# A change to a kernel

A Trainium2 kernel in raw Bass. Each change is traced through the code before it is run; then its result is given, and at the end why.

## The inputs

From the reference program:

~~~python
kernel_name = 'mk_adaln_d2_jaxref_r8_f9ac0c'
~~~

The reference program's inputs, by name, type and shape:

~~~text
L0_attn_J: float32 [4, 1024, 128]
L0_attn_W_Q: float32 [128, 128]
L0_attn_W_K: float32 [128, 128]
L0_attn_gamma: float32 [128]
L0_attn_beta: float32 [128]
L0_ffn_gate_w: float32 [8, 128]
L0_ffn_gate_b: float32 [8]
L0_ffn_w1: float32 [8, 128, 512]
L0_ffn_b1: float32 [8, 512]
L0_ffn_w2: float32 [8, 512, 128]
L0_ffn_b2: float32 [8, 128]
L0_c: float32 [4, 128]
L0_wmod: float32 [128, 768]
L1_attn_W_emb: float32 [2048, 128]
L1_attn_W_anchor: float32 [64, 64]
L1_attn_W_out: float32 [128, 1024]
L1_attn_b_out: float32 [128]
L1_ffn_w1_w: float32 [512, 128]
L1_ffn_w1_s: float32 [512]
L1_ffn_w2_w: float32 [512, 128]
L1_ffn_w2_s: float32 [512]
L1_ffn_h1_w: float32 [512, 512]
L1_ffn_h1_s: float32 [512]
L1_ffn_h2_w: float32 [512, 512]
L1_ffn_h2_s: float32 [512]
L1_ffn_w3_w: float32 [128, 512]
L1_ffn_w3_s: float32 [128]
L1_c: float32 [4, 128]
L1_wmod: float32 [128, 768]
~~~

## The kernel

This version passes the check below. Parts that the changes do not touch are left out, as marked.

~~~python
from contextlib import ExitStack
import concourse.bass as bass
from concourse import mybir
ALU = mybir.AluOpType
ACT = mybir.ActivationFunctionType
F32 = mybir.dt.float32
F32R = mybir.dt.float32r
X = mybir.AxisListType.X
B, N, D = 4, 1024, 128
T = N // 128
G, GT = 2, 4
GW = GT * 128
E, HC = 8, 4
H, DH, A = 16, 64, 64
AC = H * A // 128
EPS = 1e-5
ACT_HI = (0, 2)
NC0, NC1 = 3, 5
NCOL = NC0 + NC1
C1B0, SB0, GB0, GA1, GABO, C1B1, SB1, GBS3 = range(NCOL)
R_C1A0, R_SA0, R_GG, R_GBETA, R_C1A1, R_SA1 = range(6)
TINY = 2.938737e-39
PREP_STEPS, MAIN_STEPS = 21, 94
class Events:
    def __init__(self, sem, jobs, by=1):
        self.sem, self.jobs, self.by = sem, list(jobs), by
        self.at = {job: i for i, job in enumerate(self.jobs)}
        self.raised = 0
    def credit(self):
        return len(self.jobs) * self.by
    def now(self, job, b):
        return self.sem, ((b + 1) * len(self.jobs) + self.at[job] + 1) * self.by
    def before(self, job, b):
        return self.sem, (b * len(self.jobs) + self.at[job] + 1) * self.by
    def raise_(self, job):
        assert self.jobs[self.raised % len(self.jobs)] == job, (job, self.jobs[self.raised])
        self.raised += 1
        return self.sem, self.by
def build(nc, ins, out):
    ctx = ExitStack()
    with ctx:
        def sb(name, shape, dt=F32):
            return ctx.enter_context(nc.sbuf_tensor(name, shape, dt))
        def sem(name):
            return ctx.enter_context(nc.semaphore(name))
# ... lines 46 to 51 left out
        anch = sb("anch", [128, 2, H * A], F32R)
        gatew = sb("gatew", [128, 2, E], F32R)
        onehot = sb("onehot", [32, 1024], F32R)
        vout = sb("vout", [128, H * 128])
# ... lines 56 to 65 left out
        xa = sb("xa", [128, T, 128])
        xb = sb("xb", [128, T, 128])
        hn = sb("hn", [128, T, 128])
# ... lines 69 to 71 left out
        tmp = sb("tmp", [128, 2, GW])
# ... lines 73 to 85 left out
        stats = sb("stats", [128, T, 6])
# ... lines 87 to 107 left out
        stage = attnT[:, :, :].rearrange("p k n -> p (k n)")
        ps = ctx.enter_context(nc.psum_tensor("ps", [128, 8, 512], F32))
        scratch = nc.dram_tensor("rows_by_batch", (B, 6 * 128), F32, kind="Internal").ap()
        def f(ap):
            return ap.bitcast(F32)
# ... lines 113 to 132 left out
        pe_fin = Events(sem("pe_fin"), ["s"] + [("C", j) for j in range(4)] + [("O", g) for g in gs2])
        def ffn_jobs(g, part):
            if part == "ab":
                return [(g, k, c) for c in cs for k in "ab"]
            return [(g, part)] if part == "y" else [(g, part, c) for c in cs]
# ... lines 138 to 174 left out
        prep_step = Events(sem("prep_step"), range(PREP_STEPS))
# ... lines 176 to 178 left out
        pool_x = Events(sem("pool_x"), ["beta", "gamma", "x"])
# ... lines 180 to 182 left out
        l_small, l_l1, l_emb, l_mod, l_mod1, l_ln, l_scr0, l_scr1, l_rows1 = (sem(n) for n in
            ("small_loaded", "ffn_loaded", "emb_loaded", "mod_loaded", "mod1_loaded", "gamma_beta_loaded",
             "rows0_written", "rows1_written", "rows1_loaded"))
        u_raw, u_rows0 = sem("raw_rows0"), sem("rows0_made")
        u_wwt = sem("wwt_made")
        l_moe = [sem(f"moe_loaded{q}") for q in range(4)]
        u_pool, u_act, u_hi, u_lo, u_pe, u_dve = (sem(n) for n in
            ("consts_made", "act_setup", "hi_parts", "lo_parts", "pe_setup", "dve_setup"))
        sets = {(0, "ab"): 0, (0, "h1"): 1, (0, "h2"): 0, (1, "ab"): 1, (1, "h1"): 0, (1, "h2"): 1}
        set_free = {(0, "ab"): (pe_fin, ("O", 1)), (0, "h1"): (pe_fin, ("O", 1)),
                    (0, "h2"): (pe_ffn, (0, "h1", 3)), (1, "ab"): (pe_ffn, (0, "h2", 3)),
                    (1, "h1"): (pe_ffn, (0, "y")), (1, "h2"): (pe_ffn, (1, "h1", 3))}
        L1_PARTS = [(fab, 0, 1024), (fh1, 1024, 2048), (fh2, 3072, 2048), (fy, 5120, 512)]
        EMB = 5632
        POOL_PARTS = 2
        block = ctx.enter_context(nc.Block())
        def by_tile(ap):
            return ap.rearrange("(p t) d -> p t d", t=T)
        @block.sync
        def _(sp):
            for ev in every:
                sp.sem_inc(ev.sem, ev.credit())
            sp.dma_start(cols[:, :], ins["cT"]).then_inc(l_mod, 16)
            wm = ring[:, 0:3, :].rearrange("p a n -> p (a n)")
            sp.dma_start(wm[:, 0:768], ins["wmod"][:, 0:768]).then_inc(l_mod, 16)
            sp.dma_start(xa[:, :, :], by_tile(ins["x"][0])).then_inc(x_loaded.sem, 16)
            sp.dma_start(cmat[0:B, 0, :], ins["gamma"].partition_broadcast(B)).then_inc(l_ln, 16)
            sp.dma_start(cmat[0:B, 1, :], ins["beta"].partition_broadcast(B)).then_inc(l_ln, 16)
# ... lines 211 to 216 left out
            def expert_weights(q):
                w = slice(q * 2048, (q + 1) * 2048)
                src = ins["w1"][:, w] if q < 2 else ins["w2"][:, slice((q - 2) * 2048, (q - 1) * 2048)]
                sp.dma_start(stage[:, w], src).then_inc(l_moe[q], 16)
            expert_weights(0)
            by_row = scratch.rearrange("b (r d) -> b r d", r=6)
# ... lines 223 to 229 left out
            sp.dma_start(xb[64:128, :, :], ins["w_out"][:, 8:16, :]).then_inc(l_emb, 16)
            sp.wait_ge(u_dve, 1)
            sp.dma_start(by_row[:, 4:6, :], rows[0:B, 4:6, :]).then_inc(l_scr1, 16)
            sp.dma_start(misc[64:128, :, :].rearrange("p a (h d) -> p (a h) d", d=128), ins["w_out"][:, 0:8, :])\
                .then_inc(l_emb, 16)
            sp.wait_ge(l_scr1, 16)
            sp.dma_start(rows[:, 4:6, :], first[4:6].partition_broadcast(128)).then_inc(l_rows1, 16)
            sp.wait_ge(u_lo, 4)
            sp.dma_start(stage[:, EMB:EMB + 2048], ins["w_emb"]).then_inc(l_emb, 16)
            sp.dma_start(stage[0:64, EMB + 2048:EMB + 2048 + A], ins["w_anchor"]).then_inc(l_emb, 16)
            sp.dma_start(stage[:, 0:EMB], ins["ffn"]).then_inc(l_l1, 16)
            def store(b):
                for g in gs2:
                    sp.wait_ge(*dve_res.now(("F", g), b))
                    sp.dma_start(by_tile(out[b])[:, g * GT:(g + 1) * GT, :], xb[:, g * GT:(g + 1) * GT, :])\
                        .then_inc(out_stored[g].sem, 16)
            with sp.Fori(0, B - 1) as b:
                sp.wait_ge(*dve_res.now(("M", 1), b))
                sp.dma_start(xa[:, :, :], by_tile(ins["x"][b + 1])).then_inc(x_loaded.sem, 16)
                sp.wait_ge(*pool_h.now(("L1", 1), b))
                sp.dma_start(rows[:, :, :], scratch[b + 1].rearrange("(r d) -> r d", r=6).partition_broadcast(128))\
# ... lines 251 to 256 left out
        def _(pool):
# ... lines 258 to 268 left out
            for base in (0, -H):
                v = oh.rearrange("p (h a) -> p h a", h=H)
                gp.affine_select(out=v, in_=v, compare_op=ALU.not_equal, fill=1.0, base=base,
                                 pattern=[[-1, H], [0, A]], channel_multiplier=1).then_inc(u_pool, 1)
                pool.wait_ge(u_pool, 14 if base == 0 else 15)
            def rstd(k, n, b):
                pool.wait_ge(*var[k].now(k, b))
                gp.tensor_tensor(rs[:, 0:n], ve[:, 0:n], neghalf[:, 0:n], ALU.pow).then_inc(*root[k].raise_(k))
            def modulate(layer, g, mul, add, b):
                h = hn[:, g * GT:(g + 1) * GT, :]
                gp.tensor_tensor(h, h, rows[:, mul, :].unsqueeze(1).broadcast_to([128, GT, 128]), ALU.mult)\
                    .then_inc(*pool_mul.raise_((layer, g)))
                pool.wait_ge(*pool_mul.now((layer, g), b))
                gp.tensor_tensor(h, h, rows[:, add, :].unsqueeze(1).broadcast_to([128, GT, 128]), ALU.add)\
                    .then_inc(*pool_h.raise_((layer, g)))
            def prepare_1(b):
                rstd("L0a", T, b)
                pool.wait_ge(*rows_loaded.now("rows", b))
                pool.wait_ge(*norm["L0a"].now("L0a", b))
                for g in gs2:
                    modulate("L0", g, R_C1A0, R_SA0, b)
                gp.tensor_tensor(xa[:, :, :], xa[:, :, :],
                                 rows[:, R_GBETA, :].unsqueeze(1).broadcast_to([128, T, 128]), ALU.add)\
                    .then_inc(*pool_x.raise_("beta"))
            def prepare_2(b):
                rstd("L0i", T, b)
                pool.wait_ge(*norm["L0i"].now("L0i", b))
                gp.tensor_tensor(hn[:, :, :], hn[:, :, :], rows[:, R_GG, :].unsqueeze(1).broadcast_to([128, T, 128]),
                                 ALU.mult).then_inc(*pool_x.raise_("gamma"))
                pool.wait_ge(*pool_x.now("gamma", b))
                gp.tensor_tensor(xa[:, :, :], xa[:, :, :], hn[:, :, :], ALU.add).then_inc(*pool_x.raise_("x"))
                rstd("L0b", T, b)
            def batch(b, more):
                acc = hn[:, GT:T, :].rearrange("p t d -> p (t d)")
                for n in ns:
                    if n % E:
                        pool.wait_ge(*dve_gated.now(n, b))
                        if n % E > 1:
                            pool.wait_ge(*pool_acc.now(n - 1, b))
                        gp.tensor_tensor(acc, acc, tmp[:, n % 2, :], ALU.add).then_inc(*pool_acc.raise_(n))
                    if n == 10:
                        rstd(("L1a", 0), GT, b)
                        pool.wait_ge(*norm[("L1a", 0)].now(("L1a", 0), b))
                        modulate("L1", 0, R_C1A1, R_SA1, b)
                rstd(("L1a", 1), GT, b)
                pool.wait_ge(*norm[("L1a", 1)].now(("L1a", 1), b))
                modulate("L1", 1, R_C1A1, R_SA1, b)
                asum = misc[:, :, :].rearrange("p a n -> p (a n)")
                for t in range(1, T):
                    pool.wait_ge(*dve_attn.now(t, b))
                    first = ring[:, 0:2, :].rearrange("p a n -> p (a n)") if t == 1 else asum
                    if t > 1:
                        pool.wait_ge(*pool_asum.now(t - 1, b))
                    gp.tensor_tensor(asum, first, ring[:, 2 * (t % 2):2 * (t % 2) + 2, :]
                                     .rearrange("p a n -> p (a n)"), ALU.add).then_inc(*pool_asum.raise_(t))
                if more:
                    prepare_1(b + 1)
                rstd(("L1b", 0), GT, b)
                rstd(("L1b", 1), GT, b)
                if more:
                    prepare_2(b + 1)
            prepare_1(0)
            prepare_2(0)
            pool.wait_ge(u_act, 3)
            gp.tensor_tensor(anch[:, 1, :], tmp[:, :, :].rearrange("p a n -> p (a n)"), f(anch[:, 0, :]), ALU.subtract)\
                .then_inc(u_lo, 1)
            for i, (w, at, n) in enumerate(L1_PARTS[:POOL_PARTS]):
                pool.wait_ge(u_hi, 5 + i)
                gp.tensor_tensor(w[:, 1, :], stage[:, at:at + n], f(w[:, 0, :]), ALU.subtract).then_inc(u_lo, 1)
            pool.wait_ge(l_rows1, 16)
            with pool.Fori(0, B - 1) as b:
                batch(b, True)
            batch(B - 1, False)
        @block.scalar
        def _(act):
            sc = nc.scalar
            def copy(dst, src, scale=1.0):
                return sc.activation(dst, src, ACT.Copy, scale=scale)
            act.wait_ge(l_mod, 32)
            sc.activation(lsum[:, 0:8].rearrange("p (l b) -> p l b", l=2), cols[:, :].rearrange("p (l b) -> p l b", l=2), ACT.Silu)\
                .then_inc(u_act, 1)
            for q in range(4):
                act.wait_ge(l_moe[q], 16)
                w, o = (w1, q) if q < 2 else (w2, q - 2)
                copy(w[:, 0, o * 2048:(o + 1) * 2048], stage[:, q * 2048:(q + 1) * 2048]).then_inc(u_hi, 1)
            def col(j):
                return cols[:, j:j + 1]
            def load_table(func):
                sc.activation(unused[:, :], ones[:, :], func)
            def from_psum(bank, dst, ev, job, func=ACT.Copy, **kw):
                sc.activation(dst, ps[:, bank, :], func, **kw).then_inc(*ev.raise_(job))
            def load_cols(layer, b):
                at, n = ((0, NC0), (NC0, NC1))[layer]
                copy(cols[:, at:at + n], modt[:, bass.ds(b * NCOL + at, n)]).then_inc(*act_cols.raise_(layer))
                act.wait_ge(*act_cols.now(layer, b))
            def prepare_1(b):
                act.wait_ge(*pe_fin.before(("O", 1), b))
                for g in gs2:
                    act.wait_ge(*pe_prep.now(("h0T", g), b))
                    from_psum(4 + g, h0T[:, g, :], act_prep, ("h0T", g))
                act.wait_ge(*pe_prep.now("gram", b))
                copy(gs[:, :], ps[:, 6, 0:128]).then_inc(*act_prep.raise_("gram"))
            def prepare_2(b):
                act.wait_ge(*act_gb.before(1, b))
                load_cols(0, b)
                act.wait_ge(*dve_hT.before(("ffn", 1), b))
                for g in gs2:
                    act.wait_ge(*pe_prep.now(("h1T", g), b))
                    from_psum(g, misc[:, g, :], act_prep, ("h1T", g), ACT.Identity, scale=col(C1B0), bias=col(SB0))
            def gates(step, g, b):
                if step == "th":
                    act.wait_ge(*dve_gap.now(g, b))
                    sc.activation(th[:, :], gap[:, :], ACT.Tanh, scale=0.5).then_inc(*act_gate.raise_(("th", g)))
                else:
                    act.wait_ge(*pe_gate.now(("wT", g), b))
                    copy(wT[:, g, :], ps[0:32, 1, :]).then_inc(*act_gate.raise_(("wT", g)))
            def attnT_out(t, b):
                if t == 0:
                    act.wait_ge(*pe_out.now(2 * E - 1, b))
                for h in range(2):
                    act.wait_ge(*pe_attnT.now((t, h), b))
                    copy(attnT[:, 4 * h:4 * h + 4, t * 128:(t + 1) * 128],
                         ps[:, h, :].rearrange("p (k n) -> p k n", k=4)).then_inc(*act_attnT.raise_((t, h)))
            def hidden(g, part, b):
                def rounded_product(c):
                    if c == 0:
                        act.wait_ge(*set_free[g, part][0].now(set_free[g, part][1], b))
                    act.wait_ge(*dve_prod.now((g, c), b))
                    copy(hid[:, sets[g, part], c, 0, :], ring[:, 2 * (c % 2) + 1, :]).then_inc(*act_hi.raise_((g, c)))
                for c in cs:
                    m = 2 * c if part == "ab" else {"h1": 8, "h2": 12}[part] + c
                    act.wait_ge(*pe_ffn.now((g, "a" if part == "ab" else part, c), b))
                    if part == "ab":
                        if c >= 2:
                            act.wait_ge(*dve_prod.now((g, c - 2), b))
                        else:
                            act.wait_ge(*(dve_split.now((0, "h2", 3), b) if g else pe_fin.now(("C", 3), b)))
                        sc.activation(ring[:, 2 * (c % 2), :], ps[:, 2 + m % 4, :], ACT.Silu,
                                      scale=fs[:, c:c + 1]).then_inc(*act_ffn.raise_((g, part, c)))
                        if c:
                            rounded_product(c - 1)
                        if c == HC - 1:
                            rounded_product(c)
                    else:
                        act.wait_ge(*dve_split.now((g, "ab", 2 + c // 2) if part == "h1" else (g, "h1", c), b))
                        if c == 0:
                            act.wait_ge(*set_free[g, part][0].now(set_free[g, part][1], b))
                        s = HC * (2 if part == "h1" else 3) + c
                        sc.activation(ring[:, c, :], ps[:, 2 + m % 4, :], ACT.Gelu, scale=fs[:, s:s + 1])
                        sc.activation(hid[:, sets[g, part], c, 0, :], ps[:, 2 + m % 4, :], ACT.Gelu,
                                      scale=fs[:, s:s + 1]).then_inc(*act_ffn.raise_((g, part, c)))
            def out_y(g, b):
                act.wait_ge(*pe_ffn.now((g, "y"), b))
                from_psum(7, tmp[:, g, :], act_y, ("F", g), ACT.Copy, scale=col(GBS3))
            def batch(b, more):
                load_table(ACT.Gelu)
                for n in ns:
# ... lines 426 to 448 left out
                    if n == 9:
                        act.wait_ge(*pool_acc.now(E - 1, b))
                        acc = hn[:, GT:T, :]
                        copy(acc, acc, scale=col(GB0)).then_inc(*act_gb.raise_(0))
                spread(2 * E - 1, b)
                load_table(ACT.Exp)
                for t in range(T + 2):
                    if t < T:
                        act.wait_ge(*pe_maxT.now(t, b))
                        if t >= 1:
                            act.wait_ge(*pe_shift.now(t - 1, b))
                        copy(mTs, ps[0:32, 1, 0:128]).then_inc(*act_maxT.raise_(t))
                    if t == T + 1:
                        act.wait_ge(*pe_z.now(T - 1, b))
                        act.wait_ge(*pool_asum.now(T - 2, b))
                        act.wait_ge(*pe_attnT.now((T - 2, 1), b))
                        copy(ring[:, 0:2, :], ps[:, 6:8, :]).then_inc(*act_z.raise_("z"))
                    if t >= 2:
                        attnT_out(t - 2, b)
# ... lines 468 to 478 left out
                    if t == 0:
                        act.wait_ge(*pool_acc.now(2 * E - 1, b))
                        copy(acc, acc, scale=col(GB0)).then_inc(*act_gb.raise_(1))
                        act.wait_ge(*act_y.before(("F", 1), b))
                        load_cols(1, b)
                act.wait_ge(*pool_acc.now(2 * E - 1, b))
                for g in gs2:
                    act.wait_ge(*pe_fin.now(("O", g), b))
                    from_psum(2 + g, tmp[:, g, :], act_y, ("A", g), ACT.Identity, scale=col(GA1), bias=col(GABO))
                    if g:
                        act.wait_ge(*pe_res.now(("h3T", 0), b))
                        act.wait_ge(*pe_fin.now("s", b))
                        from_psum(0, misc[:, 0, :], act_h3T, 0, ACT.Identity, scale=col(C1B1), bias=col(SB1))
                if more:
                    prepare_1(b + 1)
                load_table(ACT.Silu)
                hidden(0, "ab", b)
                act.wait_ge(*pe_res.now(("h3T", 1), b))
                from_psum(0, misc[:, 1, :], act_h3T, 1, ACT.Identity, scale=col(C1B1), bias=col(SB1))
                load_table(ACT.Gelu)
                hidden(0, "h1", b)
                hidden(0, "h2", b)
                load_table(ACT.Silu)
                hidden(1, "ab", b)
                load_table(ACT.Gelu)
                out_y(0, b)
                hidden(1, "h1", b)
                if more:
                    prepare_2(b + 1)
                hidden(1, "h2", b)
                if more:
                    gates("th", 0, b + 1)
                out_y(1, b)
            def spread(n, b):
                act.wait_ge(*pe_wb.now(n, b))
                act.wait_ge(*(dve_gated.now(n - 2, b) if n >= 2 else dve_hT.now(("moe", n), b)))
                from_psum(0, misc[:, n % 2, :], act_wb, n)
            prepare_1(0)
            act.wait_ge(l_l1, 16)
            for w, at, n in L1_PARTS:
                copy(w[:, 0, :], stage[:, at:at + n]).then_inc(u_hi, 1)
            act.wait_ge(u_pe, 4)
            copy(tmp[:, :, :], ps[:, 6:8, :], scale=DH ** -0.5).then_inc(u_act, 1)
            act.wait_ge(u_act, 2)
            copy(anch[:, 0, :], tmp[:, :, :].rearrange("p a n -> p (a n)")).then_inc(u_act, 1)
            act.wait_ge(u_pe, 5)
            copy(vout[:, :], ps[:, 2:6, :].rearrange("p a n -> p (a n)")).then_inc(u_act, 1)
            act.wait_ge(u_dve, 2)
            prepare_2(0)
            gates("th", 0, 0)
            act.wait_ge(u_lo, 9)
            with act.Fori(0, B - 1) as b:
                batch(b, True)
            batch(B - 1, False)
        @block.vector
        def _(dve):
            v = nc.vector
            flat = "p a n -> p (a n)"
            chain = [0]
            u_chain = sem("setup_chain")
            def link(ins_):
                chain[0] += 1
                ins_.then_inc(u_chain, 1)
                dve.wait_ge(u_chain, chain[0])
            def settle(own, ins_):
                ev, b = own
                at = ev.raised % len(ev.jobs)
                ins_.then_inc(*ev.raise_(at))
                dve.wait_ge(*ev.now(at, b))
            def settle_alone(own, ins_):
                settle(own, ins_)
                v.memset(pad[:, :], 0.0)
            def layer_norm_stats(own, k, srcs):
                n = len(srcs)
                for i, s in enumerate(srcs):
                    last = v.bn_stats(stats[:, i, :], s)
                settle_alone(own, last)
                for i in range(n):
                    last = v.bn_aggr(mv[:, i, :], stats[:, i, :])
                settle(own, last)
                v.tensor_scalar(ve[:, 0:n], mv[:, 0:n, 1], EPS, None, ALU.add).then_inc(*var[k].raise_(k))
            def layer_norm_apply(own, k, srcs, dst):
                dve.wait_ge(*root[k].now(k, own[1]))
                for i, s in enumerate(srcs):
                    last = v.tensor_scalar(dst[:, i, :], s, mv[:, i, 0:1], rs[:, i:i + 1],
                                           ALU.subtract, ALU.mult)
                last.then_inc(*norm[k].raise_(k))
            def layer_norm(own, k, srcs, dst):
                layer_norm_stats(own, k, srcs)
                layer_norm_apply(own, k, srcs, dst)
            def tiles(x, g):
                return [x[:, t, :] for t in range(g * GT, (g + 1) * GT)]
            def split(own, dst_hi, dst_lo, src, ev, job):
                settle(own, v.tensor_copy(dst_hi, src))
                v.tensor_tensor(dst_lo, src, f(dst_hi), ALU.subtract).then_inc(*ev.raise_(job))
            def prepare_1(b, part):
                own, x = (prep_step, b), tiles(xa, 0) + tiles(xa, 1)
                if part == "stats":
                    dve.wait_ge(*x_loaded.now("x", b))
                    layer_norm_stats(own, "L0a", x)
                else:
                    dve.wait_ge(*pe_z.before(T - 1, b))
                    layer_norm_apply(own, "L0a", x, hn)
            def prepare_2(b):
                dve.wait_ge(*pe_prep.now("P", b))
                v.scalar_tensor_tensor(pmat[:, :], ps[:, 7, 0:128], D ** -0.5, ident[:, :], ALU.mult, ALU.add)\
                    .then_inc(*dve_p.raise_("P"))
            def prepare_3(b, part):
                own = (prep_step, b)
                jn = [ps[:, g, t * 128:(t + 1) * 128] for g in gs2 for t in range(GT)]
                if part == "stats":
                    for g in gs2:
                        dve.wait_ge(*pe_prep.now(("jn", g), b))
                    layer_norm_stats(own, "L0i", jn)
                    return
                layer_norm_apply(own, "L0i", jn, hn)
            def prepare_4(b):
                dve.wait_ge(*pool_x.now("x", b))
                layer_norm((prep_step, b), "L0b", tiles(xa, 0) + tiles(xa, 1), hn)
            def prepare_5(b):
                own = (prep_step, b)
                dve.wait_ge(*pe_ffn.before((1, "b", 3), b))
                for g in gs2:
                    dve.wait_ge(*act_prep.now(("h1T", g), b))
                    split(own, hT[:, 0, g, :], hT[:, 1, g, :], misc[:, g, :], dve_hT, ("moe", g))
            def gates(g, b, step):
                own = (step, b)
                def over_e(ap):
                    return ap.unsqueeze(2).broadcast_to([128, GT, E])
                dve.wait_ge(*pe_gate.now(("gate", g), b))
                settle_alone(own, v.tensor_tensor(gt[:, :, :], ps[:, 1, 0:GT * E].rearrange("p (t e) -> p t e", t=GT),
                                                  gateb[:, :].unsqueeze(1).broadcast_to([128, GT, E]), ALU.add))
                for t in range(GT):
                    last = v.max(top[:, t, :], gt[:, t, :])
                settle(own, last)
                if g:
                    dve.wait_ge(*act_gate.now(("th", 0), b))
                v.tensor_tensor(gap[:, :], top[:, :, 0], top[:, :, 1], ALU.subtract)\
                    .then_inc(*dve_gap.raise_(g))
                v.tensor_tensor(above[:, :, :], gt[:, :, :], over_e(top[:, :, 1]), ALU.is_gt)
                settle(own, v.tensor_tensor(equal[:, :, :], gt[:, :, :], over_e(top[:, :, 1]), ALU.is_equal))
                settle_alone(own, v.tensor_tensor(equal[:, :, :], equal[:, :, :],
                                                  order[:, :].unsqueeze(1).broadcast_to([128, GT, E]), ALU.mult))
                for t in range(GT):
                    last = v.max(tops[:, t, :], equal[:, t, :])
                settle(own, last)
                v.tensor_tensor(wa[:, 0, :], top[:, :, 0], top[:, :, 1], ALU.is_gt)
                settle(own, v.tensor_tensor(wa[:, 1, :], tops[:, :, 0], tops[:, :, 1], ALU.subtract))
                settle(own, v.tensor_tensor(wa[:, 0, :], wa[:, 0, :], wa[:, 1, :], ALU.mult))
                settle(own, v.tensor_tensor(wa[:, 0, :], wa[:, 0, :], tops[:, :, 1], ALU.add))
                settle(own, v.tensor_tensor(equal[:, :, :], equal[:, :, :], over_e(wa[:, 0, :]), ALU.is_ge))
                dve.wait_ge(*act_gate.now(("th", g), b))
                v.tensor_scalar(wa[:, 0, :], th[:, :], 0.5, 0.5, ALU.mult, ALU.add)
                settle(own, v.tensor_scalar(wa[:, 1, :], th[:, :], -0.5, 0.5, ALU.mult, ALU.add))
                v.tensor_tensor(above[:, :, :], above[:, :, :], over_e(wa[:, 0, :]), ALU.mult)
                settle(own, v.tensor_tensor(equal[:, :, :], equal[:, :, :], over_e(wa[:, 1, :]), ALU.mult))
                settle(own, v.tensor_tensor(above[:, :, :], above[:, :, :], equal[:, :, :], ALU.add))
                if g:
                    dve.wait_ge(*pe_gate.now(("wT", 0), b))
                for r in range(2):
                    last = v.tensor_copy(w32[:, :, 0:8, r], above[:, :, :])
                settle(own, last)
                for r in range(2):
                    last = v.tensor_tensor(w32[:, :, 8:16, r], above[:, :, :], f(w32[:, :, 0:8, r]), ALU.subtract)
                last.then_inc(*dve_w.raise_(g))
            def split_hidden(job, slot, s, c, b, hi_made):
                if hi_made:
                    v.tensor_tensor(hid[:, s, c, 1, :], ring[:, slot, :], f(hid[:, s, c, 0, :]), ALU.subtract)\
                        .then_inc(*dve_split.raise_(job))
                else:
                    split((main_step, b), hid[:, s, c, 0, :], hid[:, s, c, 1, :], ring[:, slot, :], dve_split, job)
# ... lines 650 to 666 left out
            def residual(p, g, src, bank, b):
                dve.wait_ge(*pe_res.now((p, g), b))
                if p == "M":
                    dve.wait_ge(*out_stored[g].before("out", b))
                v.tensor_tensor(xb[:, g * GT:(g + 1) * GT, :], src[:, g * GT:(g + 1) * GT, :],
                                ps[:, bank, :].rearrange("p (t d) -> p t d", t=GT), ALU.add)\
                    .then_inc(*dve_res.raise_((p, g)))
            def residual_stats(p, g, k, src, b):
                residual(p, g, src, 1, b)
                dve.wait_ge(*dve_res.now((p, g), b))
                layer_norm_stats((main_step, b), (k, g), tiles(xb, g))
            def normalized(g, k, b):
                dst = hn[:, g * GT:(g + 1) * GT, :] if k == "L1a" else misc[:, g, :].rearrange("p (t d) -> p t d", t=GT)
                layer_norm_apply((main_step, b), (k, g), tiles(xb, g), dst)
            def hT_attn(g, b):
                dve.wait_ge(*pe_res.now(("h2T", g), b))
                dve.wait_ge(*pe_hid.now(g * 32 + 31, b))
                split((main_step, b), hT[:, 0, g, :], hT[:, 1, g, :], ps[:, 1, :], dve_hT, ("attn", g))
            def hT_ffn(g, b):
                dve.wait_ge(*act_h3T.now(g, b))
                split((main_step, b), hT[:, 0, g, :], hT[:, 1, g, :], misc[:, g, :], dve_hT, ("ffn", g))
# ... lines 688 to 700 left out
            def normalize(t, b):
                own = (main_step, b)
                dve.wait_ge(*act_exp.now(t, b))
                e = ring[:, 2 * (t % 2):2 * (t % 2) + 2, :].rearrange("p k (h a) -> p (k h) a", a=A)
                settle(own, v.tensor_reduce(lsum[:, :], e, X, ALU.add))
                settle(own, v.reciprocal(lrec[:, :], lsum[:, :]))
                v.tensor_tensor(e, e, lrec[:, :].unsqueeze(2).broadcast_to([128, H, A]), ALU.mult)\
                    .then_inc(*dve_attn.raise_(t))
            def hidden(g, part, b, midway=None):
                ev, job = set_free[g, part]
                dve.wait_ge(*ev.now(job, b))
                def remainder(c):
                    dve.wait_ge(*act_hi.now((g, c), b))
                    split_hidden((g, part, c), 2 * (c % 2) + 1, sets[g, part], c, b, True)
                for c in cs:
                    dve.wait_ge(*act_ffn.now((g, part, c), b))
                    if part == "ab":
                        dve.wait_ge(*pe_ffn.now((g, "b", c), b))
                        if c >= 2:
                            dve.wait_ge(*dve_split.now((g, part, c - 2), b))
                        slot = 2 * (c % 2) + 1
                        v.scalar_tensor_tensor(ring[:, slot, :], ps[:, 2 + (2 * c + 1) % 4, :],
                                               fs[:, HC + c:HC + c + 1], ring[:, slot - 1, :], ALU.mult, ALU.mult)\
                            .then_inc(*dve_prod.raise_((g, c)))
                        if c:
                            remainder(c - 1)
                        if c == HC - 1:
                            remainder(c)
                    else:
                        split_hidden((g, part, c), c, sets[g, part], c, b, True)
                        if c == 1 and midway:
                            midway()
            def batch(b, more):
# ... lines 734 to 793 left out
                hT_ffn(0, b)
                normalized(1, "L1b", b)
                hidden(0, "ab", b)
                hT_ffn(1, b)
                if more:
                    prepare_2(b + 1)
                hidden(0, "h1", b)
                if more:
                    prepare_3(b + 1, "stats")
                hidden(0, "h2", b, (lambda: prepare_3(b + 1, "apply")) if more else None)
                hidden(1, "ab", b)
                if more:
                    prepare_4(b + 1)
                hidden(1, "h1", b)
                residual("F", 0, xb, 7, b)
                if more:
                    prepare_5(b + 1)
                hidden(1, "h2", b)
                if more:
                    gates(0, b + 1, prep_step)
                residual("F", 1, xb, 7, b)
                for ev in (prep_step, main_step):
                    assert ev.raised % len(ev.jobs) == 0, (ev.raised, len(ev.jobs))
            prepare_1(0, "stats")
            raw = misc[0:B, :, :].rearrange(flat)
            raw1 = xb[0:B, :, :].rearrange("p t d -> p (t d)")
            m = [raw[:, 0:768].rearrange("p (j d) -> p j d", j=6), raw1[:, 0:768].rearrange("p (j d) -> p j d", j=6)]
            def modulation(l):
                for j in range(2):
                    last = v.tensor_copy(m[l][:, 3 * j:3 * j + 3, :].rearrange("p j d -> p (j d)"),
                                         ps[0:B, 2 + 2 * l + j, 0:384])
                link(last)
                mj = m[l].rearrange("p (a j) d -> p j a d", a=2)
                v.tensor_scalar(mj[:, 1], mj[:, 1], 1.0, None, ALU.add)
                v.tensor_scalar(cmat[0:B, 2:4, :], mj[:, 2], 0.0, 2.0, ALU.is_ge, ALU.mult)
                link(v.scalar_tensor_tensor(cmat[0:B, 4:6, :], mj[:, 2], -1.0, mj[:, 2], ALU.mult, ALU.max))
                link(v.tensor_scalar(cmat[0:B, 4:6, :], cmat[0:B, 4:6, :], 0.25, None, ALU.max))
                link(v.scalar_tensor_tensor(mj[:, 2], cmat[0:B, 2:4, :], -1.0, cmat[0:B, 4:6, :], ALU.add, ALU.mult))
            dve.wait_ge(u_raw, 1)
            modulation(0)
            v.tensor_copy(rows[0:B, R_C1A0, :], m[0][:, 1, :])
            v.tensor_copy(rows[0:B, R_SA0, :], m[0][:, 0, :])
            dve.wait_ge(l_ln, 32)
            v.tensor_tensor(rows[0:B, R_GG, :], m[0][:, 2, :], cmat[0:B, 0, :], ALU.mult)
            v.tensor_tensor(rows[0:B, R_GBETA, :], m[0][:, 2, :], cmat[0:B, 1, :], ALU.mult).then_inc(u_rows0, 1)
            prepare_1(0, "apply")
            dve.wait_ge(u_pe, 1)
            modulation(1)
            v.tensor_copy(rows[0:B, R_C1A1, :], m[1][:, 1, :])
            v.tensor_copy(rows[0:B, R_SA1, :], m[1][:, 0, :]).then_inc(u_dve, 1)
            dve.wait_ge(l_small, 8 * 16)
            dve.wait_ge(u_pe, 2)
            v.tensor_copy(wwt[:, :], ps[:, 3, 0:128]).then_inc(u_wwt, 1)
            mt = modt[:, :].rearrange("p (b j) -> p b j", b=B)
            pt = ps[:, 2, 0:7 * B].rearrange("p (j b) -> p b j", b=B)
            dve.wait_ge(u_pe, 3)
            v.tensor_copy(mt[:, :, C1B0:GA1 + 1], pt[:, :, 0:4])
            v.tensor_scalar(mt[:, :, GABO], pt[:, :, 3], nmax[:, 0:1], None, ALU.mult)
            v.tensor_copy(mt[:, :, C1B1:SB1 + 1], pt[:, :, 4:6])
            v.tensor_scalar(mt[:, :, GBS3], pt[:, :, 6], fs[:, 4 * HC:4 * HC + 1], None, ALU.mult).then_inc(u_dve, 1)
            for q in range(4):
                dve.wait_ge(u_hi, q + 1)
                w, o = (w1, q) if q < 2 else (w2, q - 2)
                v.tensor_tensor(w[:, 1, o * 2048:(o + 1) * 2048], stage[:, q * 2048:(q + 1) * 2048],
                                f(w[:, 0, o * 2048:(o + 1) * 2048]), ALU.subtract).then_inc(u_lo, 1)
            dve.wait_ge(u_pool, 15)
            link(v.tensor_copy(onehot[:, :], tmp[0:32, :, :].rearrange(flat)))
            link(v.tensor_copy(gatew[:, 0, :], vout[:, 256:256 + E]))
            link(v.tensor_tensor(gatew[:, 1, :], vout[:, 256:256 + E], f(gatew[:, 0, :]), ALU.subtract))
            prepare_2(0)
            prepare_3(0, "stats")
            prepare_3(0, "apply")
            prepare_4(0)
            for i, (w, at, n) in enumerate(L1_PARTS[POOL_PARTS:]):
                dve.wait_ge(u_hi, 5 + POOL_PARTS + i)
                v.tensor_tensor(w[:, 1, :], stage[:, at:at + n], f(w[:, 0, :]), ALU.subtract).then_inc(u_lo, 1)
            prepare_5(0)
            gates(0, 0, prep_step)
            dve.wait_ge(u_lo, 9)
            with dve.Fori(0, B - 1) as b:
                batch(b, True)
            batch(B - 1, False)
        @block.tensor
        def _(pe):
            te = nc.tensor
            def transposes(bank, srcs, ev, job, rows_=128):
                for i, s in enumerate(srcs):
                    last_ = te.transpose(ps[0:rows_, bank, i * 128:(i + 1) * 128], s, ident[:, :])
                last_.then_inc(*ev.raise_(job))
            def three(out_, w, x, first, last_, all_=True):
                te.matmul(out_, w(0), x(0), start=first, stop=False)
                if not all_:
                    return te.matmul(out_, w(0), x(1), start=False, stop=last_)
                te.matmul(out_, w(0), x(1), start=False, stop=False)
                return te.matmul(out_, w(1), x(0), start=False, stop=last_)
            def tiles(x, g):
                return [x[:, t, :] for t in range(g * GT, (g + 1) * GT)]
            def quarters(x):
                return [x[:, t * 128:(t + 1) * 128] for t in range(GT)]
            def prepare_1(b):
                for g in gs2:
                    pe.wait_ge(*pool_h.now(("L0", g), b))
                    pe.wait_ge(*dve_c.before(3, b))
                    transposes(4 + g, tiles(hn, g), pe_prep, ("h0T", g))
            def prepare_1b(b):
                pe.wait_ge(*act_z.before("z", b))
                for t in ts:
                    last = te.matmul(ps[:, 6, 0:128], hn[:, t, :], hn[:, t, :], start=t == 0, stop=t == T - 1)
                last.then_inc(*pe_prep.raise_("gram"))
            def prepare_2(b):
                pe.wait_ge(*act_prep.now("gram", b))
                te.matmul(ps[:, 7, 0:128], wwt[:, :], gs[:, :], start=True, stop=True).then_inc(*pe_prep.raise_("P"))
            def prepare_3(b):
                pe.wait_ge(*dve_p.now("P", b))
                for g in gs2:
                    pe.wait_ge(*act_prep.now(("h0T", g), b))
                    pe.wait_ge(*(dve_res.before(("A", 1), b) if g else act_h3T.before(1, b)))
                    for t in range(GT):
                        last = te.matmul(ps[:, g, t * 128:(t + 1) * 128], h0T[:, g, t * 128:(t + 1) * 128],
                                         pmat[:, :], start=True, stop=True)
                    last.then_inc(*pe_prep.raise_(("jn", g)))
            def prepare_4(b):
                pe.wait_ge(*norm["L0b"].now("L0b", b))
                for g in gs2:
                    transposes(g, tiles(hn, g), pe_prep, ("h1T", g))
            def gates(g, b):
                pe.wait_ge(*dve_hT.now(("moe", 1), b))
                if g:
                    pe.wait_ge(*act_gate.now(("wT", 0), b))
                for t in range(GT):
                    last = three(ps[:, 1, t * E:(t + 1) * E], lambda i: hT[:, i, g, t * 128:(t + 1) * 128],
                                 lambda i: gatew[:, i, :], True, True)
                last.then_inc(*pe_gate.raise_(("gate", g)))
            def gates_transposed(g, b):
                pe.wait_ge(*dve_w.now(g, b))
                transposes(1, [f(w32[:, t, :, :]).rearrange("p a r -> p (a r)") for t in range(GT)],
                           pe_gate, ("wT", g), 32)
            def first_product(n, b):
                g, e = divmod(n, E)
                for c in cs:
                    mm = n * HC + c
                    pe.wait_ge(*(act_gelu.now(mm - 4, b) if mm >= 4 else act_ffn.before((1, "h2", c), b)))
                    at = (e * HC + c) * 128
                    three(ps[:, 2 + mm % 4, :], lambda i: w1[:, i, at:at + 128], lambda i: hT[:, i, g, :],
                          True, True).then_inc(*pe_hid.raise_(mm))
            def spread_gates(n, b):
                g, e = divmod(n, E)
                pe.wait_ge(*(act_wb.now(n - 1, b) if n else act_prep.now(("h1T", 0), b)))
                pe.wait_ge(*act_gate.now(("wT", g), b))
                te.matmul(ps[:, 0, :], onehot[:, e * 128:(e + 1) * 128], wT[:, g, :], start=True, stop=True)\
                    .then_inc(*pe_wb.raise_(n))
            def second_product(n, b):
                e = n % E
                if n >= 2:
                    pe.wait_ge(*dve_gated.now(n - 2, b))
                else:
                    pe.wait_ge(*(dve_res.before(("F", 1), b) if n else act_prep.now("gram", b)))
                for c in cs:
                    pe.wait_ge(*dve_split.now(n * HC + c, b))
                    at = (e * HC + c) * 128
                    last_ = three(ps[:, 6 + n % 2, :], lambda i: w2[:, i, at:at + 128],
                                  lambda i: hid[:, n % 2, c, i, :], c == 0, c == HC - 1)
                last_.then_inc(*pe_out.raise_(n))
            def logits(t, b):
                pe.wait_ge(*dve_hT.now(("attn", t // GT), b))
                pe.wait_ge(*(act_exp.now(t - 2, b) if t >= 2 else act_gelu.now(G * E * HC - 1, b)))
                tok = slice((t % GT) * 128, (t % GT + 1) * 128)
                for h in range(2):
                    last_ = three(ps[:, 2 + 2 * (t % 2) + h, :], lambda i: hT[:, i, t // GT, tok],
                                  lambda i: anch[:, i, h * 512:(h + 1) * 512], True, True)
                last_.then_inc(*pe_logits.raise_(t))
            def max_transposed(t, b):
                pe.wait_ge(*dve_max.now(t, b))
                if t == 0:
                    pe.wait_ge(*dve_hT.now(("attn", 0), b))
                if t == 2:
                    pe.wait_ge(*dve_res.now(("M", 1), b))
                if t == 3:
                    pe.wait_ge(*dve_hT.now(("attn", 1), b))
                if t >= 3:
                    pe.wait_ge(*act_attnT.now((t - 3, 1), b))
                transposes(1, [f(m32[:, :])], pe_maxT, t, 32)
            def shift(t, b):
                pe.wait_ge(*act_maxT.now(t, b))
                for h in range(2):
                    last_ = te.matmul(ps[:, 2 + 2 * (t % 2) + h, :], mTs, onehot[:, h * 512:(h + 1) * 512],
                                      start=False, stop=True, skip_group_check=True)
                last_.then_inc(*pe_shift.raise_(t))
            def gather(t, b):
                pe.wait_ge(*dve_attn.now(t, b))
                for h in range(2):
                    last_ = te.matmul(ps[:, 6 + h, :], hn[:, t, :], ring[:, 2 * (t % 2) + h, :],
                                      start=t == 0, stop=t == T - 1)
                last_.then_inc(*pe_z.raise_(t))
            def attn_transposed(t, b):
                for h in range(2):
                    if t:
                        pe.wait_ge(*act_attnT.now((t - 1, h), b))
                    elif h == 0:
                        pe.wait_ge(*act_wb.now(2 * E - 1, b))
                    if h == 1 and t + 2 < T:
                        pe.wait_ge(*act_maxT.now(t + 2, b))
                    transposes(h, quarters(ring[:, 2 * (t % 2) + h, :]), pe_attnT, (t, h))
            def outputs(g, ks, b):
                for k in ks:
                    if g == 0 and k % 2 == 0:
                        pe.wait_ge(*dve_c.now(k // 2, b))
                    last_ = te.matmul(ps[:, 2 + g, :], cmat[:, k, :], attnT[:, k, g * GW:(g + 1) * GW],
                                      start=k == 0, stop=k == AC - 1)
                if k == AC - 1:
                    last_.then_inc(*pe_fin.raise_(("O", g)))
            def residual_transposed(p, g, bank, b):
                pe.wait_ge(*act_y.now((p, g), b))
                if p == "F":
                    if g:
                        pe.wait_ge(*dve_res.now(("F", 0), b))
                else:
                    pe.wait_ge(*(dve_res.now(("A", 0), b) if g else dve_srec.now("s", b)))
                transposes(bank, quarters(tmp[:, g, :]), pe_res, (p, g))
            def h3_transposed(g, b):
                pe.wait_ge(*norm[("L1b", g)].now(("L1b", g), b))
                pe.wait_ge(*(act_h3T.now(0, b) if g else dve_flag.now("flag", b)))
                transposes(0, quarters(misc[:, g, :]), pe_res, ("h3T", g))
            def bank_read(g, m_, b):
                if m_ < 4:
                    return act_ffn.now((0, "h2", m_), b) if g else act_y.now(("A", 1), b)
                m_ -= 4
                if m_ >= 8:
                    return act_ffn.now((g, "h1", m_ - 8), b)
                return dve_prod.now((g, m_ // 2), b) if m_ % 2 else act_ffn.now((g, "ab", m_ // 2), b)
            def first_layer(g, b, all_):
                pe.wait_ge(*dve_hT.now(("ffn", g), b))
                for c in cs:
                    for k in range(2):
                        m_ = 2 * c + k
                        pe.wait_ge(*bank_read(g, m_, b))
                        at = (k * HC + c) * 128
                        three(ps[:, 2 + m_ % 4, :], lambda i: fab[:, i, at:at + 128], lambda i: hT[:, i, g, :],
                              True, True, all_).then_inc(*pe_ffn.raise_((g, "ab"[k], c)))
# ... lines 1033 to 1044 left out
            def last_layer(g, src_set, b, all_):
                if g:
                    pe.wait_ge(*dve_res.now(("F", 0), b))
                for kc in cs:
                    pe.wait_ge(*dve_split.now((g, "h2", kc), b))
                    last_ = three(ps[:, 7, :], lambda i: fy[:, i, kc * 128:(kc + 1) * 128],
                                  lambda i: hid[:, src_set, kc, i, :], kc == 0, kc == HC - 1, all_)
                last_.then_inc(*pe_ffn.raise_((g, "y")))
# ... lines 1053 to 1204 left out
def kernel(**inputs):
# ... lines 1206 to 1209 left out
    def c(a):
        return np.ascontiguousarray(a)
    def out_chunks(w, k):
        o, n = w.shape
        return w.T.reshape(k, 128, o).transpose(1, 0, 2).reshape(128, k * o)
# ... lines 1215 to 1237 left out
    aps = {k: nc.dram_tensor(f"in_{k}", a.shape, mybir.dt.from_np(a.dtype), kind="ExternalInput").ap()
           for k, a in arrays.items()}
    out = nc.dram_tensor("out_x", (B, N, D), F32, kind="ExternalOutput").ap()
# ... lines 1241 to 1244 left out
~~~

## The check

Each version is built for the chip and then run in the instruction-level simulator with its race detector on. The run must end, and the outputs must be finite and agree with the reference within bounds. A version can fail by a data race, a semaphore race, a deadlock, NaN or inf, wrong values, a read of memory that it has not written, or a refusal by the build. The simulator fills memory that was never written with NaN and refuses most reads of bytes that still belong to an earlier tile. The race detector takes semaphore waits and drains, with what follows from them, as order. Queue order serves between TensorE's matmuls and transposes, except in the row-tile case below; on another engine it does not order a compute instruction's write after an earlier compute instruction's read, whatever the distance. It also counts as data races, when nothing orders them, two engines on one PSUM bank and 32-partition quadrant, reads included; two matmuls from different row tiles of one tiling mode into one bank and quadrant; and two Pool instructions in which different Q7 cores both read or both write the same 16 partitions, the cores being counted from each operand's start partition. A wait on an engine's compute instruction covers its earlier compute instructions. Most reads of SBUF or PSUM bytes last written under another tensor's name are refused, padding included.

## Change 1, to the kernel above

~~~diff
--- before.py
+++ after.py
@@ -194,7 +194,6 @@
                     (1, "h1"): (pe_ffn, (0, "y")), (1, "h2"): (pe_ffn, (1, "h1", 3))}
         L1_PARTS = [(fab, 0, 1024), (fh1, 1024, 2048), (fh2, 3072, 2048), (fy, 5120, 512)]
         EMB = 5632
-        POOL_PARTS = 2
         block = ctx.enter_context(nc.Block())
         def by_tile(ap):
             return ap.rearrange("(p t) d -> p t d", t=T)
@@ -329,12 +328,9 @@
                     prepare_2(b + 1)
             prepare_1(0)
             prepare_2(0)
-            pool.wait_ge(u_act, 3)
-            gp.tensor_tensor(anch[:, 1, :], tmp[:, :, :].rearrange("p a n -> p (a n)"), f(anch[:, 0, :]), ALU.subtract)\
-                .then_inc(u_lo, 1)
-            for i, (w, at, n) in enumerate(L1_PARTS[:POOL_PARTS]):
-                pool.wait_ge(u_hi, 5 + i)
-                gp.tensor_tensor(w[:, 1, :], stage[:, at:at + n], f(w[:, 0, :]), ALU.subtract).then_inc(u_lo, 1)
+            w, at, n = L1_PARTS[2]
+            pool.wait_ge(u_hi, 7)
+            gp.tensor_tensor(w[:, 1, :], stage[:, at:at + n], f(w[:, 0, :]), ALU.subtract).then_inc(u_lo, 1)
             pool.wait_ge(l_rows1, 16)
             with pool.Fori(0, B - 1) as b:
                 batch(b, True)
@@ -347,10 +343,12 @@
             act.wait_ge(l_mod, 32)
             sc.activation(lsum[:, 0:8].rearrange("p (l b) -> p l b", l=2), cols[:, :].rearrange("p (l b) -> p l b", l=2), ACT.Silu)\
                 .then_inc(u_act, 1)
-            for q in range(4):
+            def expert_hi(q):
                 act.wait_ge(l_moe[q], 16)
                 w, o = (w1, q) if q < 2 else (w2, q - 2)
                 copy(w[:, 0, o * 2048:(o + 1) * 2048], stage[:, q * 2048:(q + 1) * 2048]).then_inc(u_hi, 1)
+            expert_hi(0)
+            expert_hi(1)
             def col(j):
                 return cols[:, j:j + 1]
             def load_table(func):
@@ -366,6 +364,7 @@
                 for g in gs2:
                     act.wait_ge(*pe_prep.now(("h0T", g), b))
                     from_psum(4 + g, h0T[:, g, :], act_prep, ("h0T", g))
+            def prepare_1b(b):
                 act.wait_ge(*pe_prep.now("gram", b))
                 copy(gs[:, :], ps[:, 6, 0:128]).then_inc(*act_prep.raise_("gram"))
             def prepare_2(b):
@@ -491,6 +490,7 @@
                         from_psum(0, misc[:, 0, :], act_h3T, 0, ACT.Identity, scale=col(C1B1), bias=col(SB1))
                 if more:
                     prepare_1(b + 1)
+                    prepare_1b(b + 1)
                 load_table(ACT.Silu)
                 hidden(0, "ab", b)
                 act.wait_ge(*pe_res.now(("h3T", 1), b))
@@ -514,16 +514,19 @@
                 act.wait_ge(*(dve_gated.now(n - 2, b) if n >= 2 else dve_hT.now(("moe", n), b)))
                 from_psum(0, misc[:, n % 2, :], act_wb, n)
             prepare_1(0)
+            expert_hi(2)
+            prepare_1b(0)
+            expert_hi(3)
+            act.wait_ge(u_pe, 4)
+            act.wait_ge(u_dve, 2)
+            copy(tmp[:, :, :], ps[:, 6:8, :], scale=DH ** -0.5).then_inc(u_act, 1)
+            act.wait_ge(u_act, 2)
+            copy(anch[:, 0, :], tmp[:, :, :].rearrange("p a n -> p (a n)")).then_inc(u_act, 1)
             act.wait_ge(l_l1, 16)
             for w, at, n in L1_PARTS:
                 copy(w[:, 0, :], stage[:, at:at + n]).then_inc(u_hi, 1)
-            act.wait_ge(u_pe, 4)
-            copy(tmp[:, :, :], ps[:, 6:8, :], scale=DH ** -0.5).then_inc(u_act, 1)
-            act.wait_ge(u_act, 2)
-            copy(anch[:, 0, :], tmp[:, :, :].rearrange("p a n -> p (a n)")).then_inc(u_act, 1)
             act.wait_ge(u_pe, 5)
             copy(vout[:, :], ps[:, 2:6, :].rearrange("p a n -> p (a n)")).then_inc(u_act, 1)
-            act.wait_ge(u_dve, 2)
             prepare_2(0)
             gates("th", 0, 0)
             act.wait_ge(u_lo, 9)
@@ -592,9 +595,13 @@
                     layer_norm_stats(own, "L0i", jn)
                     return
                 layer_norm_apply(own, "L0i", jn, hn)
-            def prepare_4(b):
-                dve.wait_ge(*pool_x.now("x", b))
-                layer_norm((prep_step, b), "L0b", tiles(xa, 0) + tiles(xa, 1), hn)
+            def prepare_4(b, part):
+                own, x = (prep_step, b), tiles(xa, 0) + tiles(xa, 1)
+                if part == "stats":
+                    dve.wait_ge(*pool_x.now("x", b))
+                    layer_norm_stats(own, "L0b", x)
+                else:
+                    layer_norm_apply(own, "L0b", x, hn)
             def prepare_5(b):
                 own = (prep_step, b)
                 dve.wait_ge(*pe_ffn.before((1, "b", 3), b))
@@ -803,7 +810,8 @@
                 hidden(0, "h2", b, (lambda: prepare_3(b + 1, "apply")) if more else None)
                 hidden(1, "ab", b)
                 if more:
-                    prepare_4(b + 1)
+                    prepare_4(b + 1, "stats")
+                    prepare_4(b + 1, "apply")
                 hidden(1, "h1", b)
                 residual("F", 0, xb, 7, b)
                 if more:
@@ -842,6 +850,10 @@
             v.tensor_copy(rows[0:B, R_C1A1, :], m[1][:, 1, :])
             v.tensor_copy(rows[0:B, R_SA1, :], m[1][:, 0, :]).then_inc(u_dve, 1)
             dve.wait_ge(l_small, 8 * 16)
+            dve.wait_ge(u_pool, 15)
+            v.tensor_copy(onehot[:, :], tmp[0:32, :, :].rearrange(flat))
+            link(v.tensor_copy(gatew[:, 0, :], vout[:, 256:256 + E]))
+            v.tensor_tensor(gatew[:, 1, :], vout[:, 256:256 + E], f(gatew[:, 0, :]), ALU.subtract)
             dve.wait_ge(u_pe, 2)
             v.tensor_copy(wwt[:, :], ps[:, 3, 0:128]).then_inc(u_wwt, 1)
             mt = modt[:, :].rearrange("p (b j) -> p b j", b=B)
@@ -851,22 +863,29 @@
             v.tensor_scalar(mt[:, :, GABO], pt[:, :, 3], nmax[:, 0:1], None, ALU.mult)
             v.tensor_copy(mt[:, :, C1B1:SB1 + 1], pt[:, :, 4:6])
             v.tensor_scalar(mt[:, :, GBS3], pt[:, :, 6], fs[:, 4 * HC:4 * HC + 1], None, ALU.mult).then_inc(u_dve, 1)
-            for q in range(4):
+            def expert_lo(q):
                 dve.wait_ge(u_hi, q + 1)
                 w, o = (w1, q) if q < 2 else (w2, q - 2)
                 v.tensor_tensor(w[:, 1, o * 2048:(o + 1) * 2048], stage[:, q * 2048:(q + 1) * 2048],
                                 f(w[:, 0, o * 2048:(o + 1) * 2048]), ALU.subtract).then_inc(u_lo, 1)
-            dve.wait_ge(u_pool, 15)
-            link(v.tensor_copy(onehot[:, :], tmp[0:32, :, :].rearrange(flat)))
-            link(v.tensor_copy(gatew[:, 0, :], vout[:, 256:256 + E]))
-            link(v.tensor_tensor(gatew[:, 1, :], vout[:, 256:256 + E], f(gatew[:, 0, :]), ALU.subtract))
+            def ffn_lo(i):
+                w, at, n = L1_PARTS[i]
+                dve.wait_ge(u_hi, 5 + i)
+                v.tensor_tensor(w[:, 1, :], stage[:, at:at + n], f(w[:, 0, :]), ALU.subtract).then_inc(u_lo, 1)
+            for q in range(3):
+                expert_lo(q)
             prepare_2(0)
+            expert_lo(3)
             prepare_3(0, "stats")
             prepare_3(0, "apply")
-            prepare_4(0)
-            for i, (w, at, n) in enumerate(L1_PARTS[POOL_PARTS:]):
-                dve.wait_ge(u_hi, 5 + POOL_PARTS + i)
-                v.tensor_tensor(w[:, 1, :], stage[:, at:at + n], f(w[:, 0, :]), ALU.subtract).then_inc(u_lo, 1)
+            dve.wait_ge(u_act, 3)
+            v.tensor_tensor(anch[:, 1, :], tmp[:, :, :].rearrange(flat), f(anch[:, 0, :]), ALU.subtract)\
+                .then_inc(u_lo, 1)
+            ffn_lo(0)
+            prepare_4(0, "stats")
+            ffn_lo(1)
+            prepare_4(0, "apply")
+            ffn_lo(3)
             prepare_5(0)
             gates(0, 0, prep_step)
             dve.wait_ge(u_lo, 9)
~~~

### Trace

**1. The hunks.**
- `POOL_PARTS` goes.
- Pool setup drops the `anch` remainder and parts 0 and 1. It now does only `L1_PARTS[2]` (`fh2`, `stage[3072:5120]`) after `u_hi` 7.
- ScalarE: the expert loop becomes `expert_hi(q)`, with 0 and 1 first.
- ScalarE: `prepare_1` is cut into `prepare_1` and `prepare_1b` (gram, bank 6, `gs`). The batch calls both.
- ScalarE setup order is now h0T, expert 2, gram, expert 3, waits on `u_pe` 4 and `u_dve` 2, `tmp`, `anch`, `l_l1`, four FFN parts, `vout`.
- VectorE: `prepare_4` is cut into "stats" and "apply". The batch calls both.
- VectorE: `onehot` and `gatew` move ahead of `u_pe` 2, with two `link`s removed.
- VectorE: expert 3 moves behind `prepare_2(0)`. The `anch` remainder and FFN parts 0, 1, 3 are done here, around `prepare_4(0)`.

**2. Counts.** `u_hi` rises on ScalarE alone: experts 0 to 3 give 1 to 4, parts 0 to 3 give 5 to 8. Waits are `q + 1` (1..4), `5 + i` (5, 6, 8) and Pool's 7, each naming its own part. `u_lo` gets four experts, `anch`, parts 0, 1, 3 from VectorE and part 2 from Pool: 4 + 1 + 3 + 1 = 9, matching `wait_ge(u_lo, 9)`. `u_act` still runs Silu 1, `tmp` 2, `anch` 3, `vout` 4.

**3. Can the two incrementing engines blur `sp.wait_ge(u_lo, 4)`?** That wait must mean all four experts, because SP then overwrites `stage[:, 0:7680]`. Pool's increment follows `u_hi` 7, which ScalarE reaches only after `act.wait_ge(l_l1, 16)`. The `l_l1` DMA is issued by SP after the very wait on `u_lo` 4, so Pool cannot supply one of the first four. VectorE's first four increments are experts 0, 1, 2, 3 in program order. Each follows `u_hi`, so ScalarE's reads of `stage` are covered too. The wait keeps one meaning.

**4. `tmp`: who reads the one-hot pattern before ScalarE overwrites it?** Pool builds it in `tmp[0:32]` up to `u_pool` 15. VectorE now waits `u_pool` 15 and copies to `onehot` before its instruction with `.then_inc(u_dve, 1)` on `GBS3`, the second `u_dve`. ScalarE does `act.wait_ge(u_dve, 2)` before `copy(tmp[:, :, :], ps[:, 6:8, :], ...)`. A wait on an engine's compute instruction covers its earlier compute instructions, so the copy out is complete. The same wait orders the reads of `vout[:, 256:256 + E]` ahead of ScalarE's `copy(vout[:, :], ...)`.

**5. The moved `gatew` reads.** `vout` is read after `dve.wait_ge(l_small, 8 * 16)`, as before, but no longer behind `u_pe` 2 and 3 and the expert waits. The DMA that fills those eight columns is left out. `l_small` is the natural semaphore for it, and the printed lines show no other. `gatew[:, 0]` keeps its `link`, so the dependent subtraction reads settled data; the Trainium skill's VectorE page warns that the pipeline drain does not itself make a same-engine read-after-write safe. The removed links stood on `onehot` and `gatew[:, 1]`, which no later VectorE instruction shown reads. TensorE reads both only after `dve_hT` or later VectorE events. `chain[0]` is counted inside `link`, so numbering follows by itself.

**6. Does expert 3 behind `prepare_2(0)` close a cycle?** VectorE waits for `("P")`, TensorE's product into bank 7. That needs `gs` from ScalarE's `prepare_1b(0)` and `u_wwt`, already raised. ScalarE reaches gram after h0T and `expert_hi(2)`, which needs only `l_moe[2]`. The danger is TensorE's setup order, left out: if the embedding product (`u_pe` 4) preceded P, it would wait on `w_emb`, hence `u_lo` 4, hence expert 3. The earlier version settles this. There `onehot` was copied out of `tmp` after all four experts, and ScalarE's last waits before its overwrite of `tmp` were on `gram`, `l_l1` and `u_pe` 4. The only later VectorE events that could order those two accesses pass through TensorE, the first being `dve_p` P. So the passing TensorE program waits P or a later event before `u_pe` 4. P therefore comes first and no cycle follows. Bank 7, read by VectorE as P and later filled by the embedding product, requires the same.

**7. Does the wait on `u_act` 3 before `prepare_4(0, "stats")` close a cycle?** The path is VectorE to ScalarE's `anch`, to `u_pe` 4, to `l_emb`, to `u_lo` 4. Expert 3 is already issued, `u_hi` 4 comes after gram, and `u_dve` 2 is behind VectorE. The `jn` statistics and apply are also already done, so TensorE may place `jn` on either side of the embedding. A cycle would need TensorE's `prepare_4(0)` transposes (`norm["L0b"]`) before `u_pe` 4. That order is left out and the old version would allow it. Nothing printed shows it, and the embedding needs banks 6 and 7, free after P, so it has no printed reason to follow h1T. This remains the one open risk.

**8. First trips of the FFN remainders.** After `u_act` 3, `ffn_lo(0)` waits `u_hi` 5, which needs `l_l1`; SP issues that after `u_lo` 4 and nothing later. Then "stats" waits Pool's `x`, which needs only `norm["L0i"]`, already raised. Pool runs `rstd("L0b")` before its wait on `u_hi` 7, so `root["L0b"]` arrives before "apply" without any FFN part. `ffn_lo(1)` waits `u_hi` 6, which ScalarE reaches independently. `ffn_lo(3)` waits 8. No engine in this chain waits on a later one.

**9. Sharing inside the split `prepare_4`.** Between stats and apply only `ffn_lo(1)` runs, touching `fh1` and `stage`, not `mv`, `ve` or `rs`. The two `settle` calls stay in stats, so `prep_step` is raised in the same order and count per batch. In the batch the two parts are adjacent, exactly the former `layer_norm`. ScalarE's h0T, h0T, gram order in `act_prep` is likewise unchanged.

**10. The moved `anch` remainder.** It reads `tmp` and `f(anch[:, 0, :])` after `u_act` 3, which covers both ScalarE writes. The next printed writers of `tmp` are in the batches, behind `u_lo` 9 on ScalarE and VectorE. The operands are all SBUF, two equal-partition inputs, legal for VectorE. The remainders' reads of `stage` also finish before `u_lo` 9, while `attnT_out` follows it.

**11. ScalarE ordering at the end of setup.** `prepare_2(0)` still follows `u_pe` 5 and `vout`, so `misc[64:128]`, holding `w_out`, is not overwritten early by h1T. `modt` is covered by the earlier wait on `u_dve` 2. Gram is read from bank 6 before the embedding is read there, as before.

**12. Weighing.** No printed line gives a race, a blurred semaphore or wrong values. The riskiest new access is ScalarE's early overwrite of `tmp`, closed by `act.wait_ge(u_dve, 2)` after the `onehot` move. The residue is TensorE's unseen setup order, where a hang is possible but unsupported. The forecast is a pass.

Verdict before the run: it passes the check (chance of passing: 80 in 100).

### Result

The version passed the check.

## Why change 1 passed

A near version failed with a data race:

~~~text
RaceCondition: Single-core race (core 0)
WRITE(tmp) without proper synchronization with prior op READ(tmp) which is DVE instruction #57, but this WRITE is only synchronized with DVE instructions through #56.
Prior Instruction I-2244 : DVE TensorCopy wait:S[consts_made]>=15 out=[dt.float32r@onehot_set:[[1024, 32], [1, 1024]]] in=[dt.float32@tmp_set:[[1024, 32], [1, 1024]]]  update:S[setup_chain]++1
Current Instruction I-559 : ACT Activation wait:S[pe_setup]>=4 out=[dt.float32@tmp_set:[[1024, 128], [1, 1024]]] in=[dt.float32@ps_set+3072:[[4096, 128], [1, 1024]], 0, 0.125, 0] func=ActivationFunctionType.Copy  update:S[act_setup]++1
~~~

From that version to this one:

~~~diff
--- before.py
+++ after.py
@@ -519,4 +519,5 @@
             expert_hi(3)
             act.wait_ge(u_pe, 4)
+            act.wait_ge(u_dve, 2)
             copy(tmp[:, :, :], ps[:, 6:8, :], scale=DH ** -0.5).then_inc(u_act, 1)
             act.wait_ge(u_act, 2)
@@ -527,5 +528,4 @@
             act.wait_ge(u_pe, 5)
             copy(vout[:, :], ps[:, 2:6, :].rearrange("p a n -> p (a n)")).then_inc(u_act, 1)
-            act.wait_ge(u_dve, 2)
             prepare_2(0)
             gates("th", 0, 0)
@@ -851,4 +851,8 @@
             v.tensor_copy(rows[0:B, R_SA1, :], m[1][:, 0, :]).then_inc(u_dve, 1)
             dve.wait_ge(l_small, 8 * 16)
+            dve.wait_ge(u_pool, 15)
+            v.tensor_copy(onehot[:, :], tmp[0:32, :, :].rearrange(flat))
+            link(v.tensor_copy(gatew[:, 0, :], vout[:, 256:256 + E]))
+            v.tensor_tensor(gatew[:, 1, :], vout[:, 256:256 + E], f(gatew[:, 0, :]), ALU.subtract)
             dve.wait_ge(u_pe, 2)
             v.tensor_copy(wwt[:, :], ps[:, 3, 0:128]).then_inc(u_wwt, 1)
@@ -873,8 +877,4 @@
             prepare_2(0)
             expert_lo(3)
-            dve.wait_ge(u_pool, 15)
-            link(v.tensor_copy(onehot[:, :], tmp[0:32, :, :].rearrange(flat)))
-            link(v.tensor_copy(gatew[:, 0, :], vout[:, 256:256 + E]))
-            link(v.tensor_tensor(gatew[:, 1, :], vout[:, 256:256 + E], f(gatew[:, 0, :]), ALU.subtract))
             prepare_3(0, "stats")
             prepare_3(0, "apply")
~~~

The place most easily broken is `tmp`. Pool builds the one-hot pattern in it, VectorE copies `tmp[0:32, :, :]` to `onehot`, and ScalarE overwrites it with `copy(tmp[:, :, :], ps[:, 6:8, :], scale=DH ** -0.5)`. The change moves that overwrite earlier, ahead of the FFN copies.

In the near version the `onehot` copy stood after `expert_lo(3)`, and ScalarE's `u_dve` 2 wait stood after the `vout` copy. Directly before the overwrite ScalarE had only `act.wait_ge(u_pe, 4)`. The message names this pair: the write to `tmp` is ordered with VectorE through #56, while the read, `DVE TensorCopy` on `consts_made` 15, is #57. One instruction was uncovered.

Here the copy follows `dve.wait_ge(u_pool, 15)` and precedes the `GBS3` instruction that raises `u_dve` to 2. ScalarE executes `act.wait_ge(u_dve, 2)` before writing `tmp`. The check's rule decides: a wait on an engine's compute instruction covers its earlier compute instructions, and an order between two engines must come from such waits or drains, with what follows from them. The same wait covers the `gatew` reads of `vout[:, 256:256 + E]` before the `vout` overwrite.

The regrouped counts also hold: `u_lo` reaches 4 + 1 + 3 + 1 = 9, and Pool's share cannot arrive before SP's wait for 4.

On a chip. No chip run of this version is shown, and a pass in the simulator leaves that open.

The trace in hindsight. The forecast was right, and step 4 decided it: the moved copy plus `act.wait_ge(u_dve, 2)` closes exactly the pair the message names.

Step 8 is false in saying that `root["L0b"]` arrives "without any FFN part": Pool's `rstd("L0b", T, b)` waits on `var["L0b"]`, which VectorE raises in `prepare_4(0, "stats")`, after `ffn_lo(0)`. No cycle follows, because `u_hi` 5 does not need `root["L0b"]` in the printed lines.

Steps 6 and 7 rested on TensorE's left-out setup order, step 6 by inference from the older version. The pass settles that doubt: no cycle arises in the simulator through P or the `anch` wait. The pass also shows that the load of the `vout` columns is ordered before the moved reads; that `l_small` is the semaphore that does it stays a guess.

To carry over. When setup work is reordered across engines around a reused buffer such as `tmp`, check that the overwriting engine waits, directly or through what another engine has waited for, on a semaphore raised by the last reader's instruction or, for a compute reader, by a later compute instruction or drain of its engine, not merely on a producer of the new data that has not itself waited for that reader.
